# A change to a kernel

A Trainium2 kernel in Tile. Each change is traced through the code before it is run; then its result is given, and at the end why.

## The kernel

This version passes the check below. Parts that the changes do not touch are left out, as marked.

~~~python
from contextlib import ExitStack
import concourse.bass as bass
import concourse.tile as tile
from concourse import mybir
from concourse._compat import with_exitstack
F32 = mybir.dt.float32
I32 = mybir.dt.int32
AF = mybir.ActivationFunctionType
ALU = mybir.AluOpType
AX = mybir.AxisListType
PSUM = bass.MemoryType.PSUM
DRAM = bass.MemoryType.DRAM
C = 128
H = W = 56
RP = 59
XL = 62 * RP + 6
# ... lines 17 to 19 left out
E = 8
FF = 512
DD = 64
KF = 29
NPIX = H * W
P8 = 8
NB = H // P8
NP = NB * NB
NCB = NB + 1
PK = P8 * (P8 + 6)
# ... lines 30 to 35 stand in the diff
    at = INT0 + h0 * RP
    return ap[:, at : at + nh * RP].rearrange("p (h w) -> p h w", w=RP)[:, :, 0:W]
def rowbc(ap, n):
    return ap.rearrange("(o c) -> o c", o=1).broadcast_to([n, ap.shape[0]])
@with_exitstack
def conv_seq_kernel(ctx: ExitStack, tc: tile.TileContext, t: dict, out: bass.AP, dbg: dict):
    nc = tc.nc
    NI = t["xp"].shape[0]
    HI = NI // 2
    J = HI * NP
    cap = int(1.25 * (NI * NPIX) / E)
    NSLOT = E * cap
    assert NI % 4 == 0 and cap % 4 == 0
    const = ctx.enter_context(tc.tile_pool(name="const", bufs=1))
    route = ctx.enter_context(tc.tile_pool(name="route", bufs=1))
    route2 = ctx.enter_context(tc.tile_pool(name="route2", bufs=1))
    dram = ctx.enter_context(tc.tile_pool(name="dram", bufs=1, space=DRAM))
    banks = tc.tile_pool(name="psum", bufs=8, space=PSUM)
    psum = banks.__enter__()
    def bank(name):
        return psum.tile([128, 512], F32, tag="bank", name=name)
    def load(pool, name, shape, src, eng=None):
        s = pool.tile(shape, F32, name=name, tag=name)
        (eng or nc.sync).dma_start(out=s, in_=src)
        return s
    ident = load(const, "ident", [128, 128], t["ident"])
    ones = const.tile([128, 128], F32, name="ones")
    nc.vector.memset(ones, 1.0)
    eps6 = const.tile([128, 1], F32, name="eps6")
# ... lines 65 to 77 stand in the diff
    ) as a4, tc.tile_pool(
        name="a5", bufs=5
    ) as a5:
        dwbB = load(a1, "dwbB", [128, C], rowbc(t["dw_bias"], 128))
        gB = load(a1, "gB", [128, C], rowbc(t["ln_gamma"], 128))
        gC = load(a1, "gC", [C, 1], t["ln_gamma"].rearrange("(c o) -> c o", o=1))
# ... lines 84 to 89 left out
        def conv(g, c0, y):
# ... lines 91 to 95 left out
            for c4 in range(0, CB, CX):
# ... lines 97 to 102 left out
                ps = bank("psa")
# ... lines 104 to 120 left out
        def block(g, y, lg, t0, n):
# ... lines 122 to 124 left out
            made = {}
# ... lines 126 to 154 left out
            def across():
                made["yT"] = []
                for i0 in range(0, n, 4):
                    ni = min(4, n - i0)
                    pt = bank("pyt")
# ... lines 160 to 211 left out
        def choose(g, lg):
            cut = slice(g * TG, (g + 1) * TG)
# ... lines 214 to 216 left out
            for r in range(2):
                top = a2.tile([128, TG], F32, name=f"top{r}", tag=f"top{r}")
                first = firsts[r][:, cut]
# ... lines 220 to 253 left out
        def plan(g, y):
            end = g + 1 == HI // 2
            lg = a2.tile([128, TG, E], F32, name="lg")
            at = {}
# ... lines 258 to 264 left out
        behind = {}
        for g in range(HI // 2):
# ... lines 267 to 274 left out
            behind = plan(g, y)
        for k in sorted(behind):
            for phase in behind[k]:
                phase()
    banks.__exit__(None, None, None)
    psum_c = tc.tile_pool(name="psum_c", bufs=6, space=PSUM)
    psum = psum_c.__enter__()
    psum_r = tc.tile_pool(name="psum_r", bufs=2, space=PSUM)
# ... lines 283 to 303 stand in the diff
        W2f = c1.tile([C, E, FF], F32, name="W2")
        W2 = W2f.rearrange("p e (k c) -> p e k c", c=C)
        for e in range(E):
            nc.sync.dma_start(out=W2[:, e], in_=t["W2"][e].rearrange("(k p) c -> p k c", p=C))
        b1t = load(c1, "b1t", [C, E, FF // C], t["b1"].rearrange("(e k) p -> p e k", e=E))
        b2t = load(c1, "b2t", [128, E * C], rowbc(t["b2"].rearrange("e c -> (e c)"), 128))
# ... lines 310 to 317 left out
        def shift():
            pb = rbank("pb1")
            for e in range(E):
                for f in range(FF // C):
                    k = e * (FF // C) + f
                    nc.tensor.matmul(
                        pb[:, k : k + 1], lhsT=W1[:, e, f * C : (f + 1) * C], rhs=bC, start=True, stop=True
                    )
            bv = b1t.rearrange("p e f -> p (e f)")
            nc.vector.tensor_tensor(out=bv, in0=bv, in1=pb[:, : E * FF // C], op=ALU.add)
# ... lines 328 to 365 stand in the diff
                    accum_out=part[:, e - e0 : e - e0 + 1],
                )
            def settle(k):
                step = 2.0 ** -k
                nc.vector.tensor_scalar(
                    out=trial, in0=bank_["n"][:, :n], scalar1=float(cap), scalar2=step, op0=ALU.is_ge, op1=ALU.mult
                )
                nc.vector.tensor_tensor(out=thr[:, es], in0=thr[:, es], in1=trial, op=ALU.add)
            def begin(k):
                if k == 1:
                    nc.vector.memset(thr[:, es], 0.5)
                else:
                    settle(k - 1)
                nc.vector.tensor_scalar(
                    out=trial, in0=thr[:, es], scalar1=2.0 ** -k, scalar2=None, op0=ALU.add
                )
# ... lines 382 to 388 stand in the diff
                    steps.append(lambda i=i: count(ALU.is_ge, trial[:, i : i + 1], e0 + i))
                steps.append(total)
            def greater(i):
                if i == 0:
                    settle(24)
# ... lines 394 to 410 stand in the diff
            trial = b1.tile([128, 1], F32, name="trial0")
            less = b1.tile([128, 2], F32, name="less0")
            met = b1.tile([128, 3], F32, name="met0")
            num = b1.tile([128, 1], F32, name="num0")
            for k in range(22, -1, -2):
                q = float(1 << k)
                nc.vector.tensor_scalar(
                    out=less, in0=offs[:, k // 2, :], scalar1=lo, scalar2=None, op0=ALU.subtract
                )
                nc.vector.tensor_scalar(out=trial, in0=lo, scalar1=q, scalar2=None, op0=ALU.add)
                for i in range(2):
                    sign = b1.tile([128, J], I16, name="sign", tag="sign")
# ... lines 423 to 433 stand in the diff
                    out=met, in0=pn[:, :3], scalar=1.0, in1=caps, op0=ALU.mult, op1=ALU.is_ge, accum_out=num
                )
                nc.vector.scalar_tensor_tensor(
                    out=lo, in0=num, scalar=q, in1=lo, op0=ALU.mult, op1=ALU.add
                )
# ... lines 439 to 453 stand in the diff
        nc.gpsimd.memset(caps[:, 1:3], float(2 * cap - 128 * J))
        offs = b1.tile([128, 12, 2], F32, name="offs")
# ... lines 456 to 586 stand in the diff
                a, b = v[k % 2], v[1 - k % 2]
                d = 1 << k
                bit = bits[:, k] if late_gates else bit_
                nc.vector.tensor_single_scalar(bit, a, d, op=ALU.bitwise_and)
                nc.vector.tensor_scalar(out=bit, in0=bit, scalar1=0.0, scalar2=None, op0=ALU.is_gt)
                nc.vector.tensor_tensor(out=mv, in0=a, in1=bit, op=ALU.mult)
# ... lines 593 to 597 left out
                    carry(k)
            def carry(k):
                d = 1 << k
                bit = bits[:, k] if late_gates else bit_
# ... lines 602 to 614 stand in the diff
                    nc.vector.memset(val[:, WV:], 0.0)
                nc.vector.tensor_scalar(
                    out=hot, in0=blocks, scalar1=start[:, 3:4], scalar2=None, op0=ALU.is_equal
# ... lines 618 to 636 left out
            if late_gates:
                steps += into
                after = [gating] + [lambda k=k: carry(k) for k in range(nbit)] + with_
            else:
                steps += into + with_
                after = []
            def slots(r, s):
                if r == 0:
# ... lines 645 to 656 stand in the diff
            xT = c2.tile([C, 512], F32, name="xT")
# ... lines 658 to 669 stand in the diff
        def spans(ns):
            full = ns // 128
            return ([(128, slice(0, full))] if full else []) + (
                [(ns % 128, slice(full, full + 1))] if ns % 128 else []
            )
        def expert(e, c0, gates, ns, xT, tick, before):
            hT = c2.tile([C, FF // C, 512], F32, name="hT")
            for f in range(FF // C):
                ph = bank("ph")
# ... lines 679 to 711 left out
            def after():
# ... lines 713 to 717 left out
                for n, q in spans(ns):
                    at = row0 + q.start * 128
                    nc.sync.dma_start(
                        out=yf[at : at + (q.stop - q.start) * n, :].rearrange("(q p) c -> p q c", p=n),
                        in_=yo[:n, q],
# ... lines 723 to 778 stand in the diff
        for s in steps:
            s()
        chunks = list(range(0, NC, 4))
        now = fetch(ids, 0)
        begun = made["x"]
        with tc.issue_after(made[0, "i"].ins):
# ... lines 785 to 789 left out
        left = lambda: None
        pairs = {0: (1, 1), 1: (2, 2), 2: (4, 2), 3: (6, 2)}
        for e in range(E):
            todo = late
            if e + 1 < E:
                todo = todo + [lambda e=e: scale(e + 1)]
            if e in pairs:
                todo = todo + search(*pairs[e])
            if e == E - 1:
# ... lines 799 to 805 stand in the diff
                todo = todo + steps
            slots_ = len(chunks) * 4 - 6
            state = [0, 0]
            def tick():
                state[0] += 1
                with tc.issue_after(begun.ins):
                    while state[1] < len(todo) and state[1] * slots_ < state[0] * len(todo):
                        todo[state[1]]()
                        state[1] += 1
            for i, c0 in enumerate(chunks):
                if i + 1 < len(chunks):
# ... lines 817 to 837 stand in the diff
    psum1 = ctx.enter_context(tc.tile_pool(name="psum_g", bufs=1, space=PSUM))
    bC = load(d1, "beta", [C, 1], t["ln_beta"].rearrange("(c o) -> c o", o=1))
    eps5 = d1.tile([128, 1], F32, name="eps5")
    nc.vector.memset(eps5, 1.0e-5)
    def batchnorm(name):
        p = load(d1, name, [128, 5], t[name])
# ... lines 844 to 856 left out
    g2b = load(d1, "g2b", [128, 1], t["cg2_b"])
    gsc, gbi = batchnorm("cgbn")
    tau = load(d1, "tau", [128, 1], t["tau"])
    neg = load(d1, "neg", [128, 128], t["neg"])
    meanw = load(d1, "meanw", [128, 128], t["meanw"])
    rw = load(d1, "rw", [2 * W, 4 * KF], t["rw"])
# ... lines 863 to 915 stand in the diff
            nm = min(4, NB - m0)
            pt = bank("pxs")
            pv = pt[:, : nm * 128].rearrange("p (q m s) -> p q m s", m=nm, s=P8)
            for m in range(nm):
                nc.tensor.transpose(pv[:, :, m, :], xs[:, m0 + m, :], ident)
            for i in range(2):
                px = interior(xps[i], rb * P8, P8)[:, :, m0 * P8 : (m0 + nm) * P8]
# ... lines 923 to 930 stand in the diff
        def taps(pf, g, k0):
            for k in range(k0, k0 + 3):
                o = ((k // 3) * 3 + 8 * g) * RP + (k % 3) * 3
                for i in range(2):
                    step["pe"] = nc.tensor.matmul(
# ... lines 936 to 940 left out
                    )
            if k0 == 6:
                nc.scalar.activation(
# ... lines 944 to 951 stand in the diff
                place(pr * NB + g + 1, xps)
                yield NB * 64
            pf = psumf.tile([128, 512], F32, name="pf")
            for k0 in (0, 3, 6):
                taps(pf, g, k0)
# ... lines 957 to 961 left out
    def transform(src, n, m, by, to, copy, more=None):
        M = by.shape[1]
        def turn(i0):
            ni = min(4, n - i0)
            pt = bank("pt")
# ... lines 967 to 987 left out
        for bank_ in turned:
            yield product(*bank_)
    def back(pr, xps, feat):
# ... lines 991 to 1055 left out
        def attended(g):
            root = bank("root")
            nc.scalar.activation(root[:, : 8 * W], feat[:, 8 * g * W : 8 * (g + 1) * W], AF.Sqrt)
            for i in range(2):
                oa = ring.tile([128, 8 * W], F32, name="oa", tag="o")
                ov = oa[:DD].rearrange("p (h w) -> p h w", w=W)
                rv = root[i * DD : (i + 1) * DD, : 8 * W].rearrange("p (h w) -> p h w", w=W)
# ... lines 1063 to 1069 left out
        for q, k0 in enumerate(starts):
# ... lines 1071 to 1086 left out
        for q, k0 in enumerate(starts):
# ... lines 1088 to 1126 left out
        yield from transform(
            lambda j: T4[:, bass.DynSlice(j, 4 * KF, step=NT)], NT, 4 * KF, iw,
            lambda j, n: (j, n), absolute,
        )
    MAIN = 2 * (NT * (64 + 4 * KF) + KF * (64 + 4 * KF)) + NT * 128 + NB * 16 * W + 2 * -(-KF // 4) * 2 * KF
# ... lines 1132 to 1156 stand in the diff
            made += max(w, 0)
            goal = max(0, made - LEAD) * FRONT // (MAIN - LEAD)
            if w < 0:
                goal = max(goal, fed - w * 3 * 8 * W)
            worked(max(w, 0))
# ... lines 1162 to 1169 left out
        this = then
def constants(np):
# ... lines 1172 to 1177 left out
    R = np.concatenate([cos, sin], 1)
# ... lines 1179 to 1181 left out
    rw = np.kron(eye, R)
    both = np.array([[[1, 0], [0, -1]], [[1, 0], [0, 1]], [[0, 1], [1, 0]], [[0, -1], [1, 0]]])
    rh = np.einsum("hbl,xab->haxl", R.reshape(H, 2, KF), both)
    ih = np.einsum("blh,xab->xlah", inv.reshape(2, KF, H), both)
    inw = inv.reshape(2, KF, W).transpose(1, 0, 2).reshape(2 * KF, W)
# ... lines 1187 to 1212 stand in the diff
        "eye2": np.tile(np.eye(DD), (2, 1)).astype(f),
        "rw": rw.astype(f),
        "rh": rh.reshape(2 * H, 4 * KF).astype(f),
        "ih": ih.reshape(4 * KF, 2 * H).astype(f),
        "iw": iw.reshape(4 * KF, 2 * W).astype(f),
    }
def layouts(np, v):
# ... lines 1220 to 1224 left out
    xp = np.zeros((n, C, XL), f)
# ... lines 1226 to 1247 left out
    zero = np.zeros(DD, f)
    def bn(v, g, b, m, bias):
        return np.tile(np.stack([v, g, b, m, bias], 1), (128 // len(v), 1))
    return {
        "xp": xp,
# ... lines 1253 to 1260 stand in the diff
        "Wg": np.concatenate([L0["Wg"], np.zeros((C, 32 - E), f)], 1),
        "bg": L0["bg"],
        "W1": L0["W1"],
        "b1": L0["b1"].reshape(E * FF // C, C),
# ... lines 1265 to 1272 left out
        "cg2_b": np.tile(L1["cg2_b"], 2)[:, None],
        "tau": np.tile(np.repeat(L1["tau"].reshape(8), 8), 2)[:, None],
    }
def kernel(**inputs):
# ... lines 1277 to 1289 left out
    shape = tuple(_np.asarray(inputs["x"]).shape)
# ... lines 1291 to 1295 left out
~~~

## The check

Each version is built for the chip and then run in the instruction-level simulator with its race detector on. The run must end, and the outputs must be finite and agree with the reference within bounds. A version can fail by a data race, a semaphore race, a deadlock, NaN or inf, wrong values, a read of memory that it has not written, or a refusal by the build. The simulator fills memory that was never written with NaN and refuses most reads of bytes that still belong to an earlier tile. Tile gives a tile its slot at its first write; tiles of one tag take their slots in the order in which the code first writes them, while other ready work may be reordered; a deadlock over slots is found when the kernel is built.

## Change 1, to the kernel above

~~~diff
--- before.py
+++ after.py
@@ -30,6 +30,7 @@
 PKS = PK, 6 * (P8 + 6)
 CB = 8
 CX = 4
+FW = NB * 128
 EARLY = 5
 BIG = 1.0e30
 def interior(ap, h0, nh):
@@ -65,13 +66,12 @@
     nc.vector.memset(eps6, 1.0e-6)
     xf = dram.tile([J * 128, C], F32, name="xf")
     yf = dram.tile([NSLOT + 1, C], F32, name="yf")
-    xe = dram.tile([EARLY * NB * 128, C], F32, name="xe")
     xfv = xf.rearrange("(j p) c -> p j c", p=128)
-    xev = xe.rearrange("(j p) c -> p j c", p=128)
     rkey = tc.tile_pool(name="rkey", bufs=1)
     rk = rkey.__enter__()
-    firsts = [rk.tile([128, J], F32, name=f"first{r}") for r in (1, 2)]
-    w1, w2 = [rk.tile([128, J], F32, name=f"w{r}") for r in (1, 2)]
+    R = J // NB
+    firsts = [rk.tile([128, FW], F32, name=f"first{r}") for r in (1, 2)]
+    w1, w2 = [rk.tile([128, FW], F32, name=f"w{r}") for r in (1, 2)]
     TG = 2 * NP
     with tc.tile_pool(name="a1", bufs=1) as a1, tc.tile_pool(name="a2", bufs=2) as a2, tc.tile_pool(
         name="a4", bufs=4
@@ -283,21 +283,92 @@
     psumr = psum_r.__enter__()
     def rbank(name):
         return psumr.tile([128, 512], F32, tag="rbank", name=name)
+    NRB = NI // 2 * NB
+    rows = {}
+    left_ = {}
+    queued = []
+    summed = set()
+    step = {}
+    work = {"since": 0}
+    def release(upto=None):
+        if not queued:
+            return
+        r, make = queued.pop(0)
+        make(yf if upto is None else yf[:upto, :])
+        left_[r] -= 1
+    def gather(r):
+        if r >= NRB:
+            return
+        xs = d6.tile([128, NB, C], F32, name="xs")
+        nc.sync.dma_start(out=xs, in_=xfv[:, r * NB : (r + 1) * NB, :])
+        ys = []
+        for s in (slot1, slot2):
+            y = d6.tile([128, NB, C], F32, name="y")
+            for m in range(NB):
+                queued.append((r,
+                    lambda of, y=y, s=s, m=m: behind(nc.gpsimd.indirect_dma_start(
+                        out=y[:, m, :],
+                        out_offset=None,
+                        in_=of,
+                        in_offset=bass.IndirectOffsetOnAxis(ap=s[:, r * NB + m : r * NB + m + 1], axis=0),
+                    ))
+                ))
+            ys.append(y)
+        rows[r] = xs, ys
+        left_[r] = 2 * NB
+    def worked(w):
+        work["since"] += w
+        while work["since"] >= PACE:
+            work["since"] -= PACE
+            release()
+    def total(r):
+        if r >= NRB or r in summed:
+            return
+        while left_[r]:
+            release()
+        summed.add(r)
+        xs, ys = rows[r]
+        for y in ys:
+            nc.vector.tensor_tensor(out=xs, in0=xs, in1=y, op=ALU.add)
+    def inputs(pr):
+        xps = [d4.tile([C, XL], F32, name="xp") for i in range(2)]
+        for i in range(2):
+            nc.sync.dma_start(out=xps[i], in_=t["xp"][pr + i * HI])
+        return xps
+    full = {}
+    def ahead(i):
+        for r in [r for r, at in full.items() if i >= at + 2]:
+            del full[r]
+            with tc.issue_after(made["x"].ins):
+                total(r)
+        for k in range(2 + i % 2):
+            if not queued:
+                if len(rows) == EARLY:
+                    return
+                gather(len(rows))
+            r = queued[0][0]
+            upto = (E - 1) * cap + min(cap, (r + 1) * FW)
+            if i * 512 < upto - (E - 1) * cap + 2 * 512:
+                return
+            release(1 + upto)
+            if not left_[r]:
+                full[r] = i
     slot1 = route2.tile([128, J], I32, name="slot1")
     slot2 = route2.tile([128, J], I32, name="slot2")
-    slot3 = route2.tile([128, EARLY * NB], I32, name="slot3")
-    WV = 128 + J
+    WV = 128 + FW
     U = -(-WV // 128)
     nbit = (WV - 1).bit_length()
     NC = -(-cap // 128)
     I16 = mybir.dt.int16
-    with tc.tile_pool(name="b1", bufs=1) as b1, tc.tile_pool(name="b2", bufs=2) as b2, tc.tile_pool(
-        name="c1", bufs=1
-    ) as c1, tc.tile_pool(name="c2", bufs=2) as c2, tc.tile_pool(name="c4", bufs=4) as c4:
+    lists_ = ExitStack()
+    b1 = lists_.enter_context(tc.tile_pool(name="b1", bufs=1))
+    b2 = lists_.enter_context(tc.tile_pool(name="b2", bufs=2))
+    experts = ExitStack()
+    c1 = experts.enter_context(tc.tile_pool(name="c1", bufs=1, side="right"))
+    c2 = experts.enter_context(tc.tile_pool(name="c2", bufs=2, side="right"))
+    c4 = experts.enter_context(tc.tile_pool(name="c4", bufs=4, side="right"))
+    if True:
         below = load(b1, "below", [128, 128], t["below"])
-        order = load(b1, "order", [128, 5, 128], t["order"])
-        m_row, m_col, m_below, m_block, m_half = [order[:, i, :] for i in range(5)]
-        reset = load(b1, "reset", [128, J], rowbc(t["reset"], 128))
         lane = load(b1, "lane", [128, 1], t["lane"])
         iota = load(b1, "iota", [128, WV], rowbc(t["iota"], 128))
         W1 = load(c1, "W1", [C, E, FF], t["W1"].rearrange("e c f -> c e f"))
@@ -328,38 +399,38 @@
         zrow = c1.tile([1, C], F32, name="zrow")
         nc.vector.memset(zrow, 0.0)
         nc.sync.dma_start(out=yf[0:1, :], in_=zrow)
-        blocks = b1.tile([128, U, NC], F32, name="blocks")
+        blocks = b1.tile([R, U, NC], F32, name="blocks")
         for u in range(U):
             nc.vector.tensor_scalar(
-                out=blocks[:, u, :], in0=iota[:, :NC], scalar1=float(-u), scalar2=None, op0=ALU.add
-            )
-        token = b1.tile([128, WV], F32, name="token")
+                out=blocks[:, u, :], in0=iota[:R, :NC], scalar1=float(-u), scalar2=None, op0=ALU.add
+            )
+        token = b1.tile([R, WV], F32, name="token")
         nc.vector.tensor_scalar(
-            out=token, in0=iota, scalar1=-128.0, scalar2=128.0, op0=ALU.add, op1=ALU.mult
+            out=token, in0=iota[:R], scalar1=-128.0, scalar2=lane[:R], op0=ALU.add, op1=ALU.add
         )
-        nc.vector.tensor_scalar(out=token, in0=token, scalar1=lane, scalar2=None, op0=ALU.add)
-        key = b1.tile([128, E, J], F32, name="key")
-        def priorities(e):
-            other = b2.tile([128, J], F32, name="junk", tag="junk")
-            for out_, f in zip((key[:, e, :], other), firsts):
+        key = b1.tile([128, E, FW], F32, name="key")
+        def priorities(e, to=None, cut=slice(0, R), n=FW):
+            to = key[:R, e, :] if to is None else to
+            other = b2.tile([128, FW], F32, name="junk", tag="junk")[cut, :n]
+            for out_, f in zip((to, other), firsts):
                 nc.vector.scalar_tensor_tensor(
-                    out=out_, in0=f, scalar=float(E - e), in1=w1, op0=ALU.is_equal, op1=ALU.mult
-                )
-            nc.vector.tensor_tensor(out=key[:, e, :], in0=key[:, e, :], in1=other, op=ALU.add)
+                    out=out_, in0=f[cut, :n], scalar=float(E - e), in1=w1[cut, :n], op0=ALU.is_equal, op1=ALU.mult
+                )
+            nc.vector.tensor_tensor(out=to, in0=to, in1=other, op=ALU.add)
         thr = b1.tile([128, E], F32, name="thr")
         room = b1.tile([128, E], F32, name="room")
         def search(e0, n):
             es = slice(e0, e0 + n)
-            part = b2.tile([128, n], F32, name="part", tag="part")
+            part = b2.tile([R, n], F32, name="part", tag="part")
             trial = b2.tile([128, n], F32, name="trial", tag="trial")
             bank_ = {}
             steps = [lambda e=e: priorities(e) for e in range(e0, e0 + n)]
             def count(op, at, e):
-                junk = b2.tile([128, J], F32, name="junk", tag="junk")
-                nc.vector.tensor_scalar(
-                    out=junk,
-                    in0=key[:, e, :],
-                    scalar1=at,
+                junk = b2.tile([128, FW], F32, name="junk", tag="junk")
+                nc.vector.tensor_scalar(
+                    out=junk[:R],
+                    in0=key[:R, e, :],
+                    scalar1=at[:R],
                     scalar2=None,
                     op0=op,
                     op1=ALU.add,
@@ -382,7 +453,7 @@
                 count(ALU.is_ge, trial[:, 0:1], e0)
             def total():
                 pn = bank_["n"] = rbank("pn")
-                nc.tensor.matmul(pn[:, :n], lhsT=ones, rhs=part, start=True, stop=True)
+                nc.tensor.matmul(pn[:, :n], lhsT=ones[:R], rhs=part, start=True, stop=True)
             for k in range(1, 25):
                 steps.append(lambda k=k: begin(k))
                 for i in range(1, n):
@@ -394,17 +465,35 @@
                 count(ALU.is_gt, thr[:, e0 + i : e0 + i + 1], e0 + i)
             def rooms():
                 nc.vector.tensor_scalar(
-                    out=room[:, es], in0=bank_["n"][:, :n], scalar1=-1.0, scalar2=float(cap), op0=ALU.mult, op1=ALU.add
+                    out=room[:, es], in0=bank_["n"][:, :n], scalar1=-1.0, scalar2=float(cap + 1), op0=ALU.mult, op1=ALU.add
                 )
             for i in range(n):
                 steps.append(lambda i=i: greater(i))
             return steps + [total, rooms]
+        def turns():
+            todo = []
+            for a in (w1, *firsts, w2):
+                for m0 in range(0, NB, 4):
+                    nm = min(4, NB - m0)
+                    pt = bank("pkt")
+                    for m in range(nm):
+                        nc.tensor.transpose(
+                            pt[:R, m * 128 : (m + 1) * 128], a[:, bass.DynSlice(m0 + m, R, step=NB)], ident
+                        )
+                    todo.append(
+                        lambda a=a, pt=pt, m0=m0, nm=nm: nc.vector.tensor_copy(
+                            a[:R, m0 * 128 : (m0 + nm) * 128], pt[:R, : nm * 128]
+                        )
+                    )
+            return todo
         def search0():
-            priorities(0)
-            k0 = b2.tile([128, J], F32, name="k0", tag="tie")
+            first = key[:, E - 1, :J]
+            priorities(0, first, slice(0, 128), J)
+            k0 = key[:, E - 2, :J]
+            beside = turns() + [lambda: priorities(0)]
             lo = b1.tile([128, 1], F32, name="lo")
             nc.vector.tensor_scalar(
-                out=k0, in0=key[:, 0, :], scalar1=-0.5, scalar2=2.0**24, op0=ALU.add, op1=ALU.mult
+                out=k0, in0=first, scalar1=-0.5, scalar2=2.0**24, op0=ALU.add, op1=ALU.mult
             )
             nc.vector.memset(lo, 0.0)
             part = b1.tile([128, 3], F32, name="part0")
@@ -423,11 +512,13 @@
                     nc.scalar.activation(
                         sign, k0, AF.Sign, bias=less[:, i : i + 1], accum_out=part[:, 1 + i : 2 + i]
                     )
-                junk = b2.tile([128, J], F32, name="junk", tag="junk")
-                nc.vector.tensor_scalar(
-                    out=junk, in0=k0, scalar1=trial, scalar2=None, op0=ALU.is_ge, op1=ALU.add,
+                junk = b2.tile([128, FW], F32, name="junk", tag="junk")
+                nc.vector.tensor_scalar(
+                    out=junk[:, :J], in0=k0, scalar1=trial, scalar2=None, op0=ALU.is_ge, op1=ALU.add,
                     accum_out=part[:, 0:1],
                 )
+                if beside:
+                    beside.pop(0)()
                 pn = rbank("pn")
                 nc.tensor.matmul(pn[:, :3], lhsT=ones, rhs=part, start=True, stop=True)
                 nc.vector.scalar_tensor_tensor(
@@ -439,15 +530,16 @@
             nc.vector.tensor_scalar(
                 out=thr[:, 0:1], in0=lo, scalar1=2.0**-24, scalar2=0.5, op0=ALU.mult, op1=ALU.add
             )
-            junk = b2.tile([128, J], F32, name="junk", tag="junk")
+            assert not beside
+            junk = b2.tile([128, FW], F32, name="junk", tag="junk")
             nc.vector.tensor_scalar(
-                out=junk, in0=key[:, 0, :], scalar1=thr[:, 0:1], scalar2=None, op0=ALU.is_gt, op1=ALU.add,
+                out=junk[:, :J], in0=first, scalar1=thr[:, 0:1], scalar2=None, op0=ALU.is_gt, op1=ALU.add,
                 accum_out=trial,
             )
             pn = rbank("pn")
             nc.tensor.matmul(pn[:, :1], lhsT=ones, rhs=trial, start=True, stop=True)
             nc.vector.tensor_scalar(
-                out=room[:, 0:1], in0=pn[:, :1], scalar1=-1.0, scalar2=float(cap), op0=ALU.mult, op1=ALU.add
+                out=room[:, 0:1], in0=pn[:, :1], scalar1=-1.0, scalar2=float(cap + 1), op0=ALU.mult, op1=ALU.add
             )
         caps = b1.tile([128, 3], F32, name="caps")
         nc.gpsimd.memset(caps[:, 0:1], float(cap))
@@ -456,131 +548,114 @@
         for k in range(12):
             for i in range(2):
                 nc.gpsimd.memset(offs[:, k, i : i + 1], 0.5 - (2 + i) * 4.0**k)
-        HJ = J // 2
-        NQB = J // NB
-        onesj = b1.tile([128, J], F32, name="onesj")
-        nc.vector.memset(onesj, 1.0)
-        s1f = b1.tile([128, J], F32, name="s1f")
-        s2f = b1.tile([128, J], F32, name="s2f")
+        HF = FW // 2
+        s1f = b1.tile([R, FW], F32, name="s1f")
+        s2f = b1.tile([R, FW], F32, name="s2f")
         nc.vector.memset(s1f, 0.0)
         nc.vector.memset(s2f, 0.0)
         made = {}
         def listing(e, ids, gates):
-            tie = b2.tile([128, J], F32, name="tie", tag="tie")
-            keep = b2.tile([128, J], F32, name="keep")
-            incl = b2.tile([128, J], F32, name="incl")
-            rank = b1.tile([128, J], F32, name="rank")
-            rows = b2.tile([128, NQB], F32, name="rows")
-            base = b2.tile([128, NQB], F32, name="base")
-            total = b2.tile([128, 1], F32, name="total")
+            tie = b2.tile([R, FW], I16, name="tie", tag="tie")
+            keep = b2.tile([R, FW], I16, name="keep")
+            incl = b2.tile([R, FW], F32, name="incl")
+            rank = b1.tile([R, FW], F32, name="rank")
+            lim = b2.tile([R, 2], F32, name="lim")
             bank_ = {}
             steps = []
+            def by_token(a):
+                return a.rearrange("p (m x s) -> p x m s", m=NB, s=P8)
+            tied = tie.rearrange("p (x m s) -> p x m s", m=NB, s=P8)
             def masks():
                 nc.vector.tensor_scalar(
-                    out=tie, in0=key[:, e, :], scalar1=thr[:, e : e + 1], scalar2=None, op0=ALU.is_equal
-                )
-                nc.vector.tensor_scalar(
-                    out=keep, in0=key[:, e, :], scalar1=thr[:, e : e + 1], scalar2=None, op0=ALU.is_gt
+                    out=tied, in0=by_token(key[:R, e, :]), scalar1=thr[:R, e : e + 1], scalar2=None, op0=ALU.is_equal
+                )
+                nc.vector.tensor_scalar(
+                    out=keep, in0=key[:R, e, :], scalar1=thr[:R, e : e + 1], scalar2=None, op0=ALU.is_gt
                 )
             steps.append(masks)
-            def along(h):
-                cut = slice(h * HJ, (h + 1) * HJ)
-                bank_["t"], bank_["u"] = rbank("prt"), rbank("pru")
-                nc.tensor.matmul(bank_["t"][:, :HJ], lhsT=m_row, rhs=tie[:, cut], start=True, stop=True)
-                nc.tensor.matmul(bank_["u"][:, :HJ], lhsT=m_col, rhs=tie[:, cut], start=True, stop=True)
-            def along2(h):
-                cut = slice(h * HJ, (h + 1) * HJ)
+            def count(to, of):
                 nc.vector.tensor_tensor_scan(
-                    out=incl[:, cut],
-                    data0=reset[:, cut],
-                    data1=bank_["t"][:, :HJ],
+                    out=to,
+                    data0=ones[:R, 0:1].broadcast_to([R, of.shape[1]]),
+                    data1=of,
                     initial=0.0,
                     op0=ALU.mult,
                     op1=ALU.add,
                 )
-                nc.vector.tensor_tensor(
-                    out=rank[:, cut], in0=bank_["u"][:, :HJ], in1=incl[:, cut], op=ALU.add
-                )
-            for h in range(2):
-                steps.append(lambda h=h: along(h))
-                steps.append(lambda h=h: along2(h))
-            def sums():
-                nc.vector.tensor_copy(rows, incl.rearrange("p (q c) -> p q c", c=NB)[:, :, NB - 1])
-                nc.vector.tensor_reduce(out=total, in_=rows, axis=AX.X, op=ALU.add)
+            def ranks(h):
+                cut = slice(h * HF, (h + 1) * HF)
+                count(rank[:, cut], tie[:, cut])
             def rowsums():
                 pb = bank_["b"] = rbank("prb")
-                nc.tensor.matmul(pb[:, :NQB], lhsT=m_block, rhs=rows, start=True, stop=True)
-                nc.tensor.matmul(pb[:, 128 : 128 + NQB], lhsT=m_below, rhs=rows, start=True, stop=True)
-                nc.tensor.matmul(pb[:, 256:257], lhsT=m_half, rhs=total, start=True, stop=True)
-            def ranks():
+                ends = rank.rearrange("p (h f) -> p h f", h=2)[:, :, HF - 1]
+                nc.tensor.matmul(pb[:R, 0:2], lhsT=below[:R, :R], rhs=ends, start=True, stop=True)
+                nc.tensor.matmul(pb[:R, 2:3], lhsT=ones[:R, :R], rhs=rank[:, HF - 1 : HF], start=True, stop=True)
+            def limits():
                 pb = bank_["b"]
-                nc.vector.tensor_copy(total, pb[:, 256:257])
-                nc.vector.tensor_tensor_scan(
-                    out=base, data0=onesj[:, :NQB], data1=pb[:, :NQB], initial=total, op0=ALU.mult, op1=ALU.add
-                )
-                nc.vector.tensor_tensor(out=base, in0=pb[:, 128 : 128 + NQB], in1=base, op=ALU.add)
-                rv = rank.rearrange("p (q c) -> p q c", c=NB)
-                nc.vector.tensor_tensor(
-                    out=rv, in0=rv, in1=base.unsqueeze(2).broadcast_to([128, NQB, NB]), op=ALU.add
-                )
+                nc.vector.tensor_scalar(
+                    out=lim, in0=pb[:R, 0:2], scalar1=-1.0, scalar2=room[:R, e : e + 1], op0=ALU.mult, op1=ALU.add
+                )
+                nc.vector.tensor_tensor(out=lim[:, 1:2], in0=lim[:, 1:2], in1=pb[:R, 2:3], op=ALU.subtract)
             def kept():
-                nc.vector.scalar_tensor_tensor(
-                    out=tie, in0=rank, scalar=room[:, e : e + 1], in1=tie, op0=ALU.is_lt, op1=ALU.mult
-                )
-                nc.vector.tensor_tensor(out=keep, in0=keep, in1=tie, op=ALU.add)
+                for h in range(2):
+                    cut = slice(h * HF, (h + 1) * HF)
+                    nc.vector.scalar_tensor_tensor(
+                        out=tie[:, cut], in0=rank[:, cut], scalar=lim[:, h : h + 1], in1=tie[:, cut],
+                        op0=ALU.is_lt, op1=ALU.mult,
+                    )
+                nc.vector.tensor_tensor(out=by_token(keep), in0=by_token(keep), in1=tied, op=ALU.add)
+            steps += [lambda: ranks(0), lambda: ranks(1), rowsums, limits, kept]
             def before():
-                nc.vector.tensor_tensor_scan(
-                    out=incl, data0=onesj, data1=keep, initial=0.0, op0=ALU.mult, op1=ALU.add
-                )
-            start = b2.tile([128, 4], F32, name="start")
-            start_i = b2.tile([128, 1], I32, name="start_i")
+                count(incl, keep)
+            start = b2.tile([R, 4], F32, name="start")
+            start_i = b2.tile([R, 1], I32, name="start_i")
             def starts():
                 pb = bank_["s"] = rbank("pst")
-                nc.tensor.matmul(pb[:, :1], lhsT=below, rhs=incl[:, J - 1 : J], start=True, stop=True)
+                nc.tensor.matmul(pb[:R, :1], lhsT=below[:R, :R], rhs=incl[:, FW - 1 : FW], start=True, stop=True)
             def starts2():
                 pb = bank_["s"]
                 nc.vector.tensor_scalar(
-                    out=start[:, 0:1], in0=pb[:, :1], scalar1=float(e * cap + 1), scalar2=None, op0=ALU.add
-                )
-                nc.vector.tensor_copy(start_i, pb[:, :1])
+                    out=start[:, 0:1], in0=pb[:R, :1], scalar1=float(e * cap + 1), scalar2=None, op0=ALU.add
+                )
+                nc.vector.tensor_copy(start_i, pb[:R, :1])
                 nc.vector.tensor_single_scalar(start_i, start_i, 127, op=ALU.bitwise_and)
                 nc.vector.tensor_copy(start[:, 1:2], start_i)
                 nc.vector.tensor_scalar(
                     out=start[:, 2:3], in0=start[:, 1:2], scalar1=-1.0, scalar2=128.0, op0=ALU.mult, op1=ALU.add
                 )
-                nc.vector.tensor_tensor(out=start[:, 3:4], in0=pb[:, :1], in1=start[:, 1:2], op=ALU.subtract)
+                nc.vector.tensor_tensor(out=start[:, 3:4], in0=pb[:R, :1], in1=start[:, 1:2], op=ALU.subtract)
                 nc.vector.tensor_scalar(
                     out=start[:, 3:4], in0=start[:, 3:4], scalar1=1.0 / 128, scalar2=None, op0=ALU.mult
                 )
-            v = [b2.tile([128, WV], I16, name=f"v{i}") for i in range(2)]
-            mv = b2.tile([128, WV], I16, name="mv")
+            v = [b2.tile([R, WV], I16, name=f"v{i}") for i in range(2)]
+            mv = b2.tile([R, WV], I16, name="mv")
             late_gates = e == 0
             if late_gates:
-                if nbit * WV <= 2 * (E - 2) * J:
-                    bits = key[:, 2:, :].rearrange("p e j -> p (e j)").bitcast(I16)[:, : nbit * WV]
+                if nbit * WV <= 2 * (E - 2) * FW:
+                    bits = key[:R, 2:, :].rearrange("p e j -> p (e j)").bitcast(I16)[:, : nbit * WV]
                     bits = bits.rearrange("p (k w) -> p k w", w=WV)
                 else:
-                    bits = b1.tile([128, nbit, WV], I16, name="bits")
+                    bits = b1.tile([R, nbit, WV], I16, name="bits")
             else:
-                bit_ = b2.tile([128, WV], I16, name="bit")
-            gv = b1.tile([128, U * 128], F32, name="gv")
+                bit_ = b2.tile([R, WV], I16, name="bit")
+            gv = b1.tile([R, U * 128], F32, name="gv")
             def shifts():
                 nc.vector.memset(v[0][:, :128], 0.0)
                 nc.vector.tensor_tensor(out=incl, in0=incl, in1=keep, op=ALU.subtract)
-                nc.vector.tensor_tensor(out=rank, in0=iota[:, :J], in1=incl, op=ALU.subtract)
+                nc.vector.tensor_tensor(out=rank, in0=iota[:R, :FW], in1=incl, op=ALU.subtract)
                 nc.vector.scalar_tensor_tensor(
                     out=v[0][:, 128:], in0=rank, scalar=start[:, 2:3], in1=keep, op0=ALU.add, op1=ALU.mult
                 )
             def gating():
                 nc.vector.memset(gv[:, :128], 0.0)
-                nc.vector.tensor_copy(gv[:, 128:WV], w2)
+                nc.vector.tensor_copy(gv[:, 128:WV], w2[:R])
                 if WV < U * 128:
                     nc.vector.memset(gv[:, WV:], 0.0)
                 nc.vector.tensor_scalar(
-                    out=tie, in0=firsts[0], scalar1=float(E - e), scalar2=None, op0=ALU.is_equal
-                )
-                nc.vector.copy_predicated(gv[:, 128:WV], tie.bitcast(I32), w1)
-            steps += [sums, rowsums, ranks, kept, before, starts, starts2, shifts]
+                    out=tie, in0=firsts[0][:R], scalar1=float(E - e), scalar2=None, op0=ALU.is_equal
+                )
+                nc.vector.copy_predicated(gv[:, 128:WV], tie, w1[:R])
+            steps += [before, starts, starts2, shifts]
             if not late_gates:
                 steps.append(gating)
             def move(k):
@@ -602,13 +677,13 @@
                 nc.vector.copy_predicated(gv[:, : WV - d], bit[:, d:], gv[:, d:WV])
             for k in range(nbit):
                 steps.append(lambda k=k: move(k))
-            val = b1.tile([128, U * 128], F32, name="val")
-            hot = b2.tile([128, U, NC], F32, name="hot")
+            val = b1.tile([R, U * 128], F32, name="val")
+            hot = b2.tile([R, U, NC], F32, name="hot")
             def values():
                 a = v[nbit % 2]
                 vl = val[:, :WV]
                 nc.vector.scalar_tensor_tensor(
-                    out=vl, in0=a, scalar=128.0, in1=token, op0=ALU.mult, op1=ALU.add
+                    out=vl, in0=a, scalar=1.0, in1=token, op0=ALU.mult, op1=ALU.add
                 )
                 nc.vector.scalar_tensor_tensor(out=vl, in0=a, scalar=0.0, in1=vl, op0=ALU.is_gt, op1=ALU.mult)
                 if WV < U * 128:
@@ -645,12 +720,25 @@
                     nc.vector.scalar_tensor_tensor(
                         out=incl, in0=incl, scalar=start[:, 0:1], in1=keep, op0=ALU.add, op1=ALU.mult
                     )
+                mine = b2.tile([128, FW], F32, name="junk", tag="junk")[:R]
                 nc.vector.scalar_tensor_tensor(
-                    out=tie, in0=firsts[r], scalar=float(E - e), in1=incl, op0=ALU.is_equal, op1=ALU.mult
-                )
-                nc.vector.tensor_tensor(out=s, in0=s, in1=tie, op=ALU.add)
+                    out=mine, in0=firsts[r][:R], scalar=float(E - e), in1=incl, op0=ALU.is_equal, op1=ALU.mult
+                )
+                nc.vector.tensor_tensor(out=s, in0=s, in1=mine, op=ALU.add)
             late = after + [lambda: slots(0, s1f), lambda: slots(1, s2f)]
             return steps, late
+        chain = {"on": False}
+        def behind(g):
+            if chain["on"]:
+                if "last" in chain:
+                    tc.add_manual_dep(
+                        g.ins,
+                        chain["last"].name,
+                        mybir.DependencyInfo(mybir.DependencyClass.NoSync, mybir.DependencyReason.DATA),
+                        reason="order of gathers",
+                    )
+                chain["last"] = g.ins
+            return g
         def fetch(ids, c0):
             ns = min(512, cap - c0 * 128)
             xg = c4.tile([128, 4, C], F32, name="xg")
@@ -658,12 +746,12 @@
             pt = bank("pxt")
             for q in range(-(-ns // 128)):
                 n = min(128, ns - q * 128)
-                nc.gpsimd.indirect_dma_start(
+                behind(nc.gpsimd.indirect_dma_start(
                     out=xg[:n, q, :],
                     out_offset=None,
                     in_=xf,
                     in_offset=bass.IndirectOffsetOnAxis(ap=ids[:n, c0 + q : c0 + q + 1], axis=0),
-                )
+                ))
                 nc.tensor.transpose(pt[:, q * 128 : q * 128 + n], xg[:n, q, :], ident[:n, :n])
             made["x"] = nc.vector.tensor_copy(xT[:, :ns], pt[:, :ns])
             return ns, xT
@@ -723,56 +811,20 @@
                     )
             return after
         def lists():
-            return b2.tile([128, NC], I32, name="ids"), b2.tile([128, NC], F32, name="gates")
-        def early():
-            last = 1 + (E - 1) * cap
-            EJ = EARLY * NB
-            idx = [b1.tile([128, EJ], I32, name=f"idx{r}") for r in range(2)]
-            spare = [
-                [w[:, 2 * i : 2 * i + 2].rearrange(f"p e {d} -> p (e {d})")[:, : NB * C] for i in range(3)]
-                for w, d in ((W1, "f"), (W2f, "f"))
-            ]
-            def indices():
-                part = b1.tile([128, EJ], F32, name="part_e")
-                rest = b1.tile([128, EJ], F32, name="rest")
-                nc.vector.tensor_tensor(out=rest, in0=s1f[:, :EJ], in1=s2f[:, :EJ], op=ALU.add)
-                for s, i in zip((s1f, s2f), idx):
-                    nc.vector.scalar_tensor_tensor(
-                        out=part, in0=s[:, :EJ], scalar=float(last), in1=s[:, :EJ], op0=ALU.is_lt, op1=ALU.mult
-                    )
-                    nc.vector.tensor_copy(i, part)
-                    nc.vector.tensor_tensor(out=rest, in0=rest, in1=part, op=ALU.subtract)
-                nc.vector.tensor_copy(slot3, rest)
-            def begin(rb):
-                nc.sync.dma_start(
-                    out=spare[rb % 2][0].rearrange("p (m c) -> p m c", c=C), in_=xfv[:, rb * NB : (rb + 1) * NB, :]
-                )
-            def rows_(rb, r, ms):
-                for m in ms:
-                    nc.gpsimd.indirect_dma_start(
-                        out=spare[rb % 2][1 + r][:, m * C : (m + 1) * C],
-                        out_offset=None,
-                        in_=yf[:last, :],
-                        in_offset=bass.IndirectOffsetOnAxis(
-                            ap=idx[r][:, rb * NB + m : rb * NB + m + 1], axis=0
-                        ),
-                    )
-            def sums(rb):
-                xs, *ys = spare[rb % 2]
-                for y in ys:
-                    nc.vector.tensor_tensor(out=xs, in0=xs, in1=y, op=ALU.add)
-                nc.sync.dma_start(
-                    out=xev[:, rb * NB : (rb + 1) * NB, :], in_=xs.rearrange("p (m c) -> p m c", c=C)
-                )
-            steps = [indices]
-            for rb in range(EARLY):
-                steps.append(lambda rb=rb: begin(rb))
-                for r in range(2):
-                    for ms in (range(4), range(4, NB)):
-                        steps.append(lambda rb=rb, r=r, ms=ms: rows_(rb, r, ms))
-                    if r == 0 and rb > 0:
-                        steps.append(lambda rb=rb: sums(rb - 1))
-            return steps + [lambda: None, lambda: None, lambda: sums(EARLY - 1)]
+            return c2.tile([128, NC], I32, name="ids"), c2.tile([128, NC], F32, name="gates")
+        def locate():
+            for s, slot in ((s1f, slot1), (s2f, slot2)):
+                to = slot.rearrange("p (r m) -> p m r", m=NB)
+                for m0 in range(0, NB, 4):
+                    nm = min(4, NB - m0)
+                    pt = rbank("pst")
+                    for m in range(nm):
+                        nc.tensor.transpose(
+                            pt[:, m * R : (m + 1) * R], s[:, (m0 + m) * 128 : (m0 + m + 1) * 128], ident[:R, :R]
+                        )
+                    nc.vector.tensor_copy(
+                        to[:, m0 : m0 + nm, :], pt[:, : nm * R].rearrange("p (m r) -> p m r", r=R)
+                    )
         ids, gates = lists()
         search0()
         steps, late = listing(0, ids, gates)
@@ -799,7 +851,14 @@
                 for s in late + [left]:
                     s()
                 left = lambda: None
-                todo = early()
+                locate()
+                lists_.close()
+                rkey.__exit__(None, None, None)
+                d4 = ctx.enter_context(tc.tile_pool(name="d4", bufs=4))
+                d6 = ctx.enter_context(tc.tile_pool(name="d6", bufs=6))
+                first_inputs = inputs(0)
+                chain["on"] = True
+                todo = []
             if e + 1 < E:
                 ids2, gates2 = lists()
                 steps, late = listing(e + 1, ids2, gates2)
@@ -817,21 +876,19 @@
                     then = fetch(ids, chunks[i + 1])
                 elif e + 1 < E:
                     then = fetch(ids2, 0)
+                if e == E - 1:
+                    ahead(i)
                 left = expert(e, c0, gates, *now, tick, left)
                 now = then
             assert state[1] == len(todo)
             if e + 1 < E:
                 ids, gates = ids2, gates2
         left()
-        nc.vector.tensor_copy(slot1, s1f)
-        nc.vector.tensor_copy(slot2, s2f)
     psum_r.__exit__(None, None, None)
     psum_c.__exit__(None, None, None)
-    rkey.__exit__(None, None, None)
+    experts.close()
     d1 = ctx.enter_context(tc.tile_pool(name="d1", bufs=1))
     d2 = ctx.enter_context(tc.tile_pool(name="d2", bufs=2))
-    d4 = ctx.enter_context(tc.tile_pool(name="d4", bufs=4))
-    d6 = ctx.enter_context(tc.tile_pool(name="d6", bufs=6))
     ring = ctx.enter_context(tc.tile_pool(name="ring", bufs=6))
     psum = ctx.enter_context(tc.tile_pool(name="psum_d", bufs=5, space=PSUM))
     psumf = ctx.enter_context(tc.tile_pool(name="psum_f", bufs=2, space=PSUM))
@@ -863,53 +920,6 @@
     rh = load(d1, "rh", [2 * H, 4 * KF], t["rh"])
     ih = load(d1, "ih", [4 * KF, 2 * H], t["ih"])
     iw = load(d1, "iw", [4 * KF, 2 * W], t["iw"])
-    NRB = NI // 2 * NB
-    AHEAD = 4
-    rows = {}
-    left = {}
-    queued = []
-    step = {}
-    work = {"since": 0}
-    def release():
-        if not queued:
-            return
-        r, make = queued.pop(0)
-        g = make()
-        left[r] -= 1
-    def gather(r):
-        if r >= NRB:
-            return
-        xs = d4.tile([128, NB, C], F32, name="xs")
-        nc.sync.dma_start(out=xs, in_=(xev if r < EARLY else xfv)[:, r * NB : (r + 1) * NB, :])
-        ys, todo = [], []
-        for s in (slot3,) if r < EARLY else (slot1, slot2):
-            y = d6.tile([128, NB, C], F32, name="y")
-            for m in range(NB):
-                todo.append((r,
-                    lambda y=y, s=s, m=m: nc.gpsimd.indirect_dma_start(
-                        out=y[:, m, :],
-                        out_offset=None,
-                        in_=yf,
-                        in_offset=bass.IndirectOffsetOnAxis(ap=s[:, r * NB + m : r * NB + m + 1], axis=0),
-                    )
-                ))
-            ys.append(y)
-        rows[r] = xs, ys
-        left[r] = len(todo)
-        queued.extend(todo)
-    def worked(w):
-        work["since"] += w
-        while work["since"] >= PACE:
-            work["since"] -= PACE
-            release()
-    def total(r):
-        if r >= NRB:
-            return
-        while left[r]:
-            release()
-        xs, ys = rows[r]
-        for y in ys:
-            nc.vector.tensor_tensor(out=xs, in0=xs, in1=y, op=ALU.add)
     def place(r, xps):
         xs, rb = rows.pop(r)[0], r % NB
         for m0 in range(0, NB, 4):
@@ -923,8 +933,6 @@
                 pi = pv[:, i * P8 : (i + 1) * P8].rearrange("p r m s -> p r (m s)")
                 nc.vector.scalar_tensor_tensor(out=px, in0=pi, scalar=bC, in1=px, op0=ALU.add, op1=ALU.add)
     def front(pr, xps, feat):
-        for i in range(2):
-            nc.sync.dma_start(out=xps[i], in_=t["xp"][pr + i * HI])
         def follow(r):
             total(r + 2)
             gather(r + 5)
@@ -944,8 +952,6 @@
                     feat[:, 8 * g * W : 8 * (g + 1) * W], pf[:, : 8 * W], AF.Gelu, scale=bsc, bias=bsh
                 )
         place(pr * NB, xps)
-        if pr == 0:
-            gather(AHEAD)
         yield NB * 64
         for g in range(NB):
             if g + 1 < NB:
@@ -1132,25 +1138,18 @@
     FRONT = NB * (NB * 64 + 9 * 8 * W)
     LEAD = MAIN // 6
     PACE = (MAIN - NT * 128 + FRONT) / (2 * NP + NB)
-    for r in range(AHEAD):
-        gather(r)
-    while queued:
-        release()
     for r in range(2):
         total(r)
-    def pair():
-        return (
-            [d4.tile([C, XL], F32, name="xp") for i in range(2)],
-            d2.tile([128, NPIX], F32, name="feat"),
-        )
-    this = pair()
+    def pair(pr):
+        return inputs(pr) if pr else first_inputs, d2.tile([128, NPIX], F32, name="feat")
+    this = pair(0)
     for w in front(0, *this):
         for i in range(4):
             release()
     for pr in range(NI // 2):
         then, steps = None, iter(())
         if pr + 1 < NI // 2:
-            then = pair()
+            then = pair(pr + 1)
             steps = front(pr + 1, *then)
         made = fed = 0
         for w in back(pr, *this):
@@ -1187,26 +1186,10 @@
     iw = np.einsum("kw,ab->kabw", inw / 2, eye)
     blk = np.kron(np.eye(16), np.ones((8, 8)))
     p = np.arange(128)
-    ph, pr, ps = p // 64, p // P8 % P8, p % P8
-    half, row = ph[:, None] == ph[None, :], pr[:, None] == pr[None, :]
-    one = half & (ps[:, None] == 0)
-    m_row = (half & row).astype(f)
-    m_block = one.astype(f)
-    order = np.stack(
-        [
-            m_row,
-            (half & row & (ps[:, None] < ps[None, :])).astype(f) - m_row,
-            (one & (pr[:, None] < pr[None, :])).astype(f) - m_block,
-            m_block,
-            ((ph[:, None] < ph[None, :]) & (ps[:, None] == 0)).astype(f),
-        ],
-        1,
-    )
     return {
         "ident": np.eye(128, dtype=f),
         "below": (p[:, None] < p[None, :]).astype(f),
-        "order": order,
-        "lane": p.astype(f)[:, None],
+        "lane": (FW * p).astype(f)[:, None],
         "revi": (E - np.arange(E)).astype(f),
         "neg": ((blk - 1) * BIG).astype(f),
         "meanw": (blk / 8).astype(f),
@@ -1253,8 +1236,7 @@
         "x8": x8.reshape(n // 4, C // CB, PK, CB, 4 * NCB * NB),
         "wt0": wt[:, :, :, :, 0].reshape(C // CB, PK, CB, P8 * P8),
         "wt1": wt[:, :6, :, :, 1].reshape(C // CB, 6 * (P8 + 6), CB, P8 * P8),
-        "iota": np.arange(128 + n // 2 * NP, dtype=f),
-        "reset": np.tile((np.arange(NB) > 0).astype(f), n // 2 * NB),
+        "iota": np.arange(128 + FW, dtype=f),
         "dw_bias": L0["dw_bias"],
         "ln_gamma": L0["ln_gamma"],
         "ln_beta": L0["ln_beta"],
~~~

### Trace

1. The hunks, in order.
- `FW = NB * 128` = 896.
- `xe` is dropped; `firsts`, `w1`, `w2` grow to `[128, FW]`; `R = J // NB`.
- `release`, `gather`, `total` move up and `inputs`, `ahead` are new beside them; `xs` goes to `d6`.
- Pools become `lists_` (b1, b2) and `experts` (c1, c2, c4, right side); `order`, `reset` go.
- `blocks`, `token`, `part` take R partitions; `key` becomes `[128, E, FW]`.
- `search` and `search0`: `cap + 1`, `turns()`, scratch inside `key`.
- `listing` is rewritten: I16 masks, `lim`, two scans.
- `values` uses 1.0; `slots` uses tag `junk`.
- `behind` chains gathers; `early` becomes `locate`; at e = 7 the list pools close and d4, d6 open.
- `front` loses its load and its `gather(AHEAD)`; the constants change.

2. Sizes. NI is not printed. The old code cut J in halves for one PSUM bank and placed NQB columns at 128, which suggests NI = 32: HI = 16, J = 784, R = 112, cap = 15680, NC = 123, 31 chunks. This is an inference; step 8 depends on it.

3. In-place turn. `a[:, bass.DynSlice(m0 + m, R, step=NB)]` reads columns m, m+7, ..., m+777, at most 783, inside the written J. The output `pt[:R, m*128:...]` holds 4 × 128 columns, one bank. The copies write `a[:R, 0:512]` and `[512:896]`, covering all 896 columns. Does the first copy destroy columns that the second group still reads? `turns()` traces all transposes before any copy, so the copies carry WAR edges. `priorities(0, first, ...)` reads the old layout before `turns()` is called, and the later `priorities(0)` is last in `beside`. There are 8 copies + 1 = 9 pops; k = 22, 20, ..., 0 gives 12 trips, so `assert not beside` holds.

4. Bank slots. `turns()` writes 8 tiles of tag `bank` while psum_c has 6. Tile 7 needs copy 1 (trip k = 22), and tile 8 needs copy 2 (trip k = 20), which follows work depending on trip 22's `pn` matmul. Strict traced order on both TensorE and VectorE would lock. However `pn` comes from `rbank`, another tag and pool, and is ready, so Tile may put it ahead of the blocked transposes. Copy 1 and copy 2 need only the two w1 groups in tiles 1 and 2. No dependency leads back, so this is no cycle, though it is the tightest spot.

5. Scratch. `first = key[:, 7, :784]` and `k0 = key[:, 6, :784]` are read only in `search0`. `priorities(0)` writes `key[:R, 0]`. `bits` needs 10 × 1024 = 10240 I16 against 2 × 6 × 896 = 10752; it is written after `search0`, and its readers are in `steps` (`move`) and `late` (`carry`) for e = 0. `search(1, 1)` touches key 1 only; keys 2 and 3 wait for e = 1. The overlay is safe.

6. Ties. Position f = m*128 + x*8 + s, and `tied` stores (x, m, s). x < 8 is the first image half, so `HF` = 448 splits exactly by half; inside it come row, then column. `below[:R, :R]` sums earlier blocks per half, and column 2 adds all of half 0, subtracted from `lim[:, 1:2]`. Inclusive rank < room + 1 equals exclusive rank < room, and both `room` writers use `cap + 1`. Views are [R,16,7,8], three free dims. Each `tensor_tensor` has at most one PSUM input. The scans write F32 from an I16 stream; the counts are exact and the accumulation is not low precision. The I16 mask for `copy_predicated` with F32 data is the form `bit[:, d:]` also uses. The Trainium skill (VectorE) says integer inputs are converted to fp32, which is exact here.

7. Lists. The token of (r, f) is (7r+m)*128+p = 896r + f. `token` is w − 128 + 896r and the shift v adds back f − (w − 128), so the factor 1.0 is right. v lies between 1 and 1023, ten bits, and `a > 0` marks kept entries. U = 8 and WV = 1024, so the pad memset is not needed. The matmul lines reading `val` and `hot` are left out; both now have R partitions. `locate` transposes [R,128] to [128,R], 4 × 112 = 448 columns, and writes `slot[:, r*7+m]`, as the gathers index it.

8. Early rows. `follow` calls `gather(r + 5)`, so rows 0 to 4 must have been created by `ahead`. Row 0 opens at i = 4 (2048 ≥ 896 + 1024). Releases accumulate 2 (i=4), 5, 7, 10, 12, 15 (i=9), ..., 42 (i=20), 55 (i=25), 57 (i=26), 67 (i=30). Release 57 makes `gather(4)`, so `rows` holds five and three gathers remain for `front`. Row 4's bound needs i ≥ 11, met. With a much smaller NI, rows 3 and 4 would be missing; the evidence of step 2 speaks against that.

9. Are the early bytes written? Slots of expert 7 for blocks 0..r are at most 7*cap + (r+1)*896, and `yf[:1 + upto]` includes that row. At `ahead(i)` chunks up to i−2 have traced their stores, that is (i−1)*512 ≥ n + 512 rows. The DRAM read overlaps those writes, so the dependency waits on their completion, which the skill page on DMA requires. Dropped tokens read row 0, zeroed by `zrow`.

10. Deadlock by the chain? `total` runs after `made["x"]`, whose fetch sits behind earlier gathers. Tag `y` has 6 slots, three rows. Row 3 first writes at release 43, i = 21, and needs `total(0)`: row 0 fills at i = 9 and is summed at i = 11. Row 4 writes at i = 26 and needs row 1, full at 15, summed at 17. Each total is traced well before, so no cycle. In steady state `total(r+2)` precedes `gather(r+5)`, again three rows. `xs` has 6 slots; row 6 needs row 0, popped by `place(0)`.

11. Closing pools. At e = 7 the late steps and `locate` run first. `ids` and `gates` moved to c2, and W1, W2, xT are in c pools. The left stack closes b2, b1, rkey, last in first out, before d4 opens. Where `bC` for `shift` lives is left out. `xp` has 4 slots; the loads moved from `front` to `inputs`, once per pair, before `place`.

12. Space while listing: b1 about 62.5 KB, b2 about 46 KB, rk 14.3 KB, c pools about 77 KB, the rest about 7.3 KB: about 202 KiB of 208 KiB, with some tiles unseen. d4 + d6 take 101.6 KB where about 123 KB is freed. The last phase grows by 2 × 3584 bytes for `xs`; its total cannot be formed.

13. Weighing. No printed line gives a fault. The riskiest access is the eight-bank turn over six slots, closed by `pn = rbank("pn")` being independent and ready; next is the early gather, closed by the `+ 2 * 512` margin. Space and NI remain uncertain. The forecast is a pass.

Verdict before the run: it passes the check (chance of passing: 76 in 100).

### Result

The version passed the check. It also gave the right result on a Trainium2 chip.

## Why change 1 passed

A near version read memory that it had not written, or went out of bounds:

~~~text
RuntimeError: Attempt to read data for sbuf tensor key_10109 (id: 916) accessed memory that's potentially conflicting with
  - stay0_110 (line 89, id: 20)
~~~

From that version to this one:

~~~diff
--- before.py
+++ after.py
@@ -491,5 +491,5 @@
             priorities(0, first, slice(0, 128), J)
             k0 = key[:, E - 2, :J]
-            beside = turns()
+            beside = turns() + [lambda: priorities(0)]
             lo = b1.tile([128, 1], F32, name="lo")
             nc.vector.tensor_scalar(
~~~

The easiest break is expert 0's key. Previously `search0` wrote and read `key[:, 0, :]`. Now its first `priorities(0, first, slice(0, 128), J)` writes `key[:, E - 1, :J]` in the token layout, for the threshold search only. `listing(0, ...)` still reads `key[:R, e, :]` in `masks`, in the new layout of R partitions by FW columns. The only writer of `key[:R, 0, :]` is the last entry of `beside = turns() + [lambda: priorities(0)]`, where `to=None` selects `key[:R, e, :]`. Its place also matters: the list is popped once per trip, so the eight in-place copies of `w1`, `firsts` and `w2` come first, the ninth trip writes the key, and `assert not beside` confirms that all were issued within the 12 trips.

The near version had `beside = turns()`. `key[:R, 0, :]` then had no writer, and the run refused a read of `key_10109` over bytes still belonging to `stay0_110`. The message does not name the reading instruction; it is likely the `is_equal` or `is_gt` in `masks` for e = 0. The deciding rule comes from the code together with the message: redirecting a write leaves every other reader of the old place in need of a writer. This version also gave the right result on a chip.

The trace in hindsight. Steps 3 and 5 decided it: step 3 put the `priorities(0)` entry last among 9 pops in 12 trips, and step 5 noted that it writes `key[:R, 0]`. Neither tied that write to the read in `masks`, and step 13 ranked the eight bank tiles over six slots, then the early gather, as the riskiest places. Step 2's NI = 32 was inferred, and the counts of step 8 rest on it. Step 12 had unseen tiles and step 11 an unseen home for `bC`. The pass settles that the build found room and no slot deadlock, that the early rows were present, and that the unseen readers of `val` and `hot` fit; it does not confirm NI itself.

To carry over. When a change sends one writer's output to scratch or gives a buffer a new layout, list every remaining reader of the old place and find the write, in the new layout and after the relayout, that serves each.
